# Four-block cross-attention stack with masks, gated memory fusion and MLPs

A Trainium2 kernel in raw Bass, and a series of changes to it. Each change is traced through the code, then its result is given.

The kernel keeps activations transposed in SBUF and runs norms, projections, attention and MLPs on 8 batches of 112 tokens, with most fp32 operands split into high and low F32R parts. SP streams weights and contexts through a raw ring, and GpSimd walks `WORK` in order, laying out masked queries along the way. In each `attention`, PE issues `scores`, then `turn` two steps later and `weigh` after `pvlag` steps, while ACT takes exponentials and copies transposed probabilities into `probsT`. The PSUM tiles opened by `begin_tile` rotate over three pool banks, recorded in `plan` and released through `emptied`. All cross-engine order comes from explicit semaphore counts such as `scored`, `exped`, `turned`, `probs_out` and `summed`.

## The inputs

The reference program's inputs, by name, type and shape:

~~~text
x: float32 [8, 112, 512]
ctx_1024: float32 [8, 375, 256]
pos_1xS: int32 [1, 112]
mask_BxS_ik0: int32 [8, 112]
mask_BxS2_bk0: bool [8, 375]
L0_xattn_ln_in_w: float32 [512]
L0_xattn_ln_post_attn_w: float32 [512]
L0_xattn_ln_post_cross_w: float32 [512]
L0_xattn_v_qkv: float32 [512, 1536]
L0_xattn_l_qkv: float32 [512, 1536]
L0_xattn_v_dense: float32 [512, 512]
L0_xattn_l_dense: float32 [512, 512]
L0_xattn_cq_w: float32 [512, 256]
L0_xattn_ckv_w: float32 [256, 512]
L0_xattn_cdense_w: float32 [256, 512]
L0_xattn_v_gate: float32 [512, 1376]
L0_xattn_v_up: float32 [512, 1376]
L0_xattn_v_down: float32 [1376, 512]
L0_xattn_l_gate: float32 [512, 1376]
L0_xattn_l_up: float32 [512, 1376]
L0_xattn_l_down: float32 [1376, 512]
L1_xattn_ln_q_g: float32 [512]
L1_xattn_ln_q_b: float32 [512]
L1_xattn_Wq: float32 [512, 1024]
L1_xattn_Wkv: float32 [256, 2048]
L1_xattn_Wo: float32 [1024, 512]
L1_xattn_attn_gate: float32 [1]
L1_xattn_ln_ff_g: float32 [512]
L1_xattn_ln_ff_b: float32 [512]
L1_xattn_W1: float32 [512, 2048]
L1_xattn_W2: float32 [2048, 512]
L1_xattn_ff_gate: float32 [1]
L2_xattn_W_mem: float32 [512, 256]
L2_xattn_W_gate: float32 [512, 1024]
L2_xattn_b_gate: float32 [512]
L2_xattn_norm_w: float32 [512]
L3_xattn_ln_q_g: float32 [512]
L3_xattn_ln_q_b: float32 [512]
L3_xattn_Wq: float32 [512, 1024]
L3_xattn_Wkv: float32 [256, 2048]
L3_xattn_Wo: float32 [1024, 512]
L3_xattn_attn_gate: float32 [1]
L3_xattn_ln_ff_g: float32 [512]
L3_xattn_ln_ff_b: float32 [512]
L3_xattn_W1: float32 [512, 2048]
L3_xattn_W2: float32 [2048, 512]
L3_xattn_ff_gate: float32 [1]
~~~

## The kernel

This version passes the check below. Parts that the changes do not touch are left out, as marked.

~~~python
from contextlib import ExitStack
import concourse.bass as bass
from concourse import mybir
F32 = mybir.dt.float32
F32R = mybir.dt.float32r
U8 = mybir.dt.uint8
I32 = mybir.dt.int32
ALU = mybir.AluOpType
ACT = mybir.ActivationFunctionType
AX_X = mybir.AxisListType.X
P = 128
SCRATCH = 1024
B, S, D = 8, 112, 512
T = B * S
HALF = T // 2
BPH = B // 2
KD = D // P
S2, CC, KEYS = 375, 256, 125
KC = CC // P
CH = S2 // KEYS
NH = 16
ITILES = 11
INNER = 1024
FF = 2048
BLOCKS = 8
SLOT = BLOCKS * P
RAW_RING = 3
RING = 4
BIG = 3.4028234663852886e38
LAG = 2
NPROB = 4
POOL = 3
STORED = [("qk", 8), ("v", 4), ("dense", 4), ("kv0", 1), ("cq", 1), ("cdense", 1), ("gu", 22), ("down", 11),
          ("kv1", 4), ("Wq1", 4), ("Wo1", 4), ("kv3", 4), ("ff1", 16), ("mem", 1), ("memT", 1), ("gate", 4),
          ("Wq3", 4), ("Wo3", 4), ("ff3", 16)]
STORED0 = {}
N_STORED = 0
for _name, _n in STORED:
    STORED0[_name] = N_STORED
    N_STORED += _n
PLAIN = {"mem", "memT", "gate"}
ETILES = 2 * ITILES
def mlp_chunks():
    out = []
    for i in range(ETILES):
        out.append(("gu", i))
        if i % 2:
            out.append(("down", i // 2))
    return out
def uses(name):
    n = dict(STORED)[name]
    if name == "gu":
        return [(half, m, c) for half in range(2) for m, c in mlp_chunks()]
    if name in ("ff1", "ff3", "gate"):
        return [(half, name, c) for half in range(2) for c in range(n)]
    return [(0, name, c) for c in range(n)]
def batches(kind, *bs):
    return [(0, kind, b) for b in bs]
def per_batch(L):
    return [u for b in range(2, B) for u in ((0, f"ctx{L}", b), (0, f"q{L}", b))]
def with_kv1(chunks):
    out = list(chunks)
    for c, u in enumerate(uses("kv1")):
        out.insert(out.index((1, "gu", 4 + 4 * c)), u)
    return out
WORK = (uses("qk") + batches("mself", 0, 1) + uses("v") + uses("dense") + batches("ctx0", 0, 1) +
        batches("mself", *range(2, B)) + uses("kv0") + uses("cq") + batches("mcross", 0, 1) +
        [u for b in range(2, B) for u in ((0, "ctx0", b), (0, "mcross", b))] + uses("cdense") + with_kv1(uses("gu")) +
        batches("ctx1", 0, 1) + uses("Wq1") + batches("q1", 0, 1) + uses("Wo1") + per_batch(1) + uses("kv3") +
        uses("ff1") + uses("mem") + uses("memT") + uses("gate") +
        batches("ctx3", 0, 1) + uses("Wq3") + batches("q3", 0, 1) + uses("Wo3") + per_batch(3) + uses("ff3"))
MASKINGS = ("mself", "mcross")
USES = [u for u in WORK if u[1] not in ("q1", "q3") + MASKINGS]
USES_OF = {name: uses(name) for name in ("kv0", "kv1", "kv3")}
USE_NO = {u: n for n, u in enumerate(USES)}
SPLITS = [u for u in WORK if u[1] not in PLAIN and u[1] not in MASKINGS]
SPLIT_NO = {u: n for n, u in enumerate(SPLITS)}
RING_USES = [u for u in SPLITS if u[1][:2] not in ("kv", "ct", "q1", "q3")]
RING_NO = {u: n for n, u in enumerate(RING_USES)}
VECS = ["L0_xattn_ln_in_w", "L0_xattn_ln_post_cross_w", "L0_xattn_ln_post_attn_w",
# ... lines 81 to 85 left out
NORMS = [("rms", "L0_xattn_ln_in_w", None, 1e-6), ("rms", "L0_xattn_ln_post_cross_w", None, 1e-6),
         ("rms", "L0_xattn_ln_post_attn_w", None, 1e-6),
         ("ln", "L1_xattn_ln_q_g", "L1_xattn_ln_q_b", 1e-5), ("ln", "L1_xattn_ln_ff_g", "L1_xattn_ln_ff_b", 1e-5),
         ("rms", "L2_xattn_norm_w", None, 1e-6),
         ("ln", "L3_xattn_ln_q_g", "L3_xattn_ln_q_b", 1e-5), ("ln", "L3_xattn_ln_ff_g", "L3_xattn_ln_ff_b", 1e-5)]
class PoolPlan:
    def __init__(self):
        self.n = 0
        self.count = {"act": 0, "dve": 0}
        self.tiles = {}
        self.order = []
    def add(self, key, who):
        self.count[who] += 1
        self.tiles[key] = (self.n, who, self.count[who])
        self.order.append((who, self.count[who]))
        self.n += 1
        return self.n - 1
class Attention:
    def __init__(self, name, nh, nk, group, pvgroup, mask, k_heads, v_heads, sem):
        self.name, self.nh, self.nk, self.group, self.pvgroup, self.mask = name, nh, nk, group, pvgroup, mask
        self.chunks = 1 if nk <= P else CH
        self.kw = nk // self.chunks
        self.steps = B * nh
        self.k_heads, self.v_heads = k_heads, v_heads
        self.pvlag = LAG + group + 1
        self.scored = sem(name + "_scored")
        self.maxed = sem(name + "_maxed")
        self.exped = sem(name + "_exped")
        self.recip = sem(name + "_recip")
        self.scaled = sem(name + "_scaled")
        self.turned = sem(name + "_turned")
        self.probs_out = sem(name + "_probs_out")
        self.summed = sem(name + "_summed")
        self.out = sem(name + "_out")
        self.k_high = sem(name + "_k_high")
        self.mask_in = [sem(f"{name}_mask_in{i}") for i in range(2)]
        self.masked = sem(name + "_masked")
def build(nc, xT, ctxF, ctxK, kmask, tt, ttT, pos, walls, vecs, gates, consts, outT):
    ctx = ExitStack()
    with ctx:
        place = [SCRATCH + 128]
        def at(name, shape, dt, offset):
            return nc.alloc_sbuf_tensor_at(name, shape, dt, offset=offset)
        def sb(name, shape, dt=F32):
            size = 1 if dt == U8 else 4
            for d in shape[1:]:
                size *= d
            offset = place[0]
            place[0] += -(-size // 32) * 32
            return at(name, shape, dt, offset)
        def sem(name):
            return ctx.enter_context(nc.semaphore(name))
# ... lines 138 to 140 left out
        o_h = place[0]
        kvwh = sb("kvwh", [P, 2 * FF], F32R)
        o_v = place[0]
        kvwl = sb("kvwl", [P, 2 * FF], F32R)
        qm = at("qm", [P, 2, KD, 4, S], F32, o_h)
        qmx = at("qmx", [P, 2, 2, KC, 8, S], F32R, o_h)
        vself = at("vself", [P, 2 * FF], F32, o_v)
        x = sb("x", [P, KD, T])
        o_f = place[0]
        nh_ = sb("nh", [P, KD, T], F32R)
        nl_ = sb("nl", [P, KD, T], F32R)
        ol8 = at("ol8", [P, INNER // P, T], F32R, o_f)
        fused = at("fused", [P, KD, T], F32, o_f)
        o_q = place[0]
        q1 = sb("q1", [P, INNER // P, T])
        qT = at("qT", [P, KD, T], F32, o_q)
        kT = at("kT", [P, KD, T], F32, o_q + 4 * KD * T)
        qch = at("qch", [P, KC, T], F32R, o_q)
        qcl = at("qcl", [P, KC, T], F32R, o_q + 4 * KC * T)
        kv0h = at("kv0h", [P, KC * 2 * CC], F32R, o_q + 8 * KC * T)
        kv0l = at("kv0l", [P, KC * 2 * CC], F32R, o_q + 8 * KC * T + 8 * KC * CC)
        oh8 = at("oh8", [P, INNER // P, T], F32R, o_q)
        hw = at("hw", [P, KC, T], F32, o_q)
        pc = at("pc", [P, KC, T], F32, o_q + 4 * KC * T)
        mc = at("mc", [P, KD, T], F32, o_q + 8 * KC * T)
        o_k = place[0]
        kh = sb("kh", [P, 2, 376], F32R)
        kl = sb("kl", [P, 2, 376], F32R)
        v1 = sb("v1", [P, 2, CH, 2 * P])
        ctxt = at("ctxt", [P, 4, CH * CC], F32, o_k)
        place[0] = max(place[0], o_k + 4 * 4 * CH * CC)
        o_c = place[0]
        ctxh = sb("ctxh", [P, 2, KC, 376], F32R)
        ctxl = sb("ctxl", [P, 2, KC, 376], F32R)
        ctxb = at("ctxb", [P, 2, KC, 376], F32, o_c)
        mask8 = sb("mask8", [S, 2, S2], U8)
        maskf = sb("maskf", [S, 2, S2])
        vm = sb("vm", [P, B, S])
        vml = sb("vml", [P, B, S])
        vmT = sb("vmT", [S, 2, B])
        o_s = place[0]
        scr = sb("scr", [P, 4, HALF])
        xc = sb("xc", [P, KD, HALF])
        qs = at("qs", [P, 2, 2, INNER // P, S], F32R, o_s)
        sq = sb("sq", [P, 2, HALF])
        total = sb("total", [P, HALF])
        std = sb("std", [P, HALF])
        rstd = sb("rstd", [P, HALF])
        cst = sb("cst", [P, C_END])
        vec = sb("vec", [P, len(VECS), KD])
        cosT = sb("cosT", [P, S])
        sinT = sb("sinT", [P, S])
        gate_in = sb("gate_in", [P, 4])
        gate_t = sb("gate_t", [P, 4])
        pick = sb("pick", [P, S])
        nmin = sb("nmin", [S, NPROB])
        rsum = sb("rsum", [S, NPROB])
        rinv = sb("rinv", [S, NPROB])
        eps = sb("eps", [P, 2])
        o_a = place[0]
        masked_t = sb("masked_t", [S, 2, S2])
        probs_t = sb("probs_t", [S, NPROB, S2])
        probsT_t = sb("probsT_t", [P, 2, 4 * S])
        hid_h = at("hid_h", [P, 2, HALF], F32R, o_a)
        hid_l = at("hid_l", [P, 2, HALF], F32R, o_a + 8 * HALF)
        vtmp = at("vtmp", [S, 2, D], F32, o_a)
        assert place[0] <= 229344, place[0]
        vS = vself[0:S, :].rearrange("p (b d) -> p b d", b=B)
        masked_s = [masked_t[:, i, :] for i in range(2)]
        probs = [probs_t[:, i, :] for i in range(NPROB)]
        probsT = [probsT_t[:, i, :] for i in range(2)]
        psum = ctx.enter_context(nc.psum_tensor("psum", [P, 8, 512], F32))
        def pool_bank(n):
            return psum[:, n % POOL, :]
        def s_bank(s):
            return psum[0:S, 3 + s % 2, :]
        def t_bank(g):
            return psum[:, 5 + g % 2, :]
        pv_bank = psum[:, 7, :]
        ident = cst[:, C_ID:C_ID + P]
        mean_w = cst[:, C_MEAN:C_MEAN + P]
        rot_w = cst[:, C_ROT:C_ROT + P]
        causal = cst[0:S, C_CAUSAL:C_CAUSAL + S]
        raw_in = [sem(f"raw_in{i}") for i in range(RAW_RING)]
        split_h = sem("split_h")
        split_l = sem("split_l")
        acc_step = sem("acc_step")
        acc_used = sem("acc_used")
        hid_done = sem("hid_done")
        hid_high = sem("hid_high")
        hid_low = sem("hid_low")
        nraw = sem("nraw")
# ... lines 233 to 240 left out
        ttT_in = sem("ttT_in")
        laid_out = sem("laid_out")
        pad_done = sem("pad_done")
        q_high = sem("q_high")
# ... lines 245 to 264 left out
        att_1 = Attention("cross1", NH, S2, 1, 2, "keys", 2, 4, sem)
        att_2 = Attention("memory", 1, S2, 1, 1, None, 0, 0, sem)
        att_3 = Attention("cross3", NH, S2, 1, 2, "keys", 2, 4, sem)
        ATT = {"0": att_c0, "1": att_1, "3": att_3}
# ... lines 269 to 275 left out
        def norm_done(eng, nn, half, k=KD - 1):
            eng.wait_ge(normed, turn_of[nn, half] * KD + k + 1)
        def tile_done(eng, key):
            _, who, count = plan.tiles[key]
            eng.wait_ge(emptied[who], count)
        def hcols(half):
            return slice(half * HALF, (half + 1) * HALF)
        def bcols(b):
            return slice(b * S, (b + 1) * S)
        def by_half(ms, mpc, hooks):
            seq = []
            for half in range(2):
                for m in range(ms):
                    seq.append(("tile", half, m, m // mpc))
                    seq += hooks.get((half, m), [])
            return seq
        def qk_order(hooks):
            seq = []
            for group in range(2):
                for half in range(2):
                    for m in range(4 * group, 4 * group + 4):
                        seq.append(("tile", half, m, m))
                        seq += hooks.get((group, half, m), [])
            return seq
        def parts(nn, half, **at_):
            out = {}
            for p, key in at_.items():
                out.setdefault(key, []).append(("norm", nn, half, p))
            return out
        def both(*hooks):
            out = {}
            for h in hooks:
                for key, v in h.items():
                    out[key] = out.get(key, []) + v
            return out
        SEQ = {
# ... lines 312 to 335 left out
        MLPS = ["mlp", "ff1", "ff3"]
        HIDDEN = {"mlp": ETILES, "ff1": 16, "ff3": 16}
        hid0 = {"mlp": 0, "ff1": 2 * ETILES, "ff3": 2 * ETILES + 32}
        def hid_no(name, half, m):
            return hid0[name] + half * HIDDEN[name] + m
        def mlp_out(name, half):
            return (MLPS.index(name) * 2 + half) * KD
        X_OF_NORM = {1: "dense", 2: "cdense", 3: "mlp", 4: "Wo1", 7: "Wo3"}
# ... lines 344 to 356 left out
        def norm_src(nn):
            return fused if nn == 5 else x
        RAW = [("qk",) + it[1:3] for it in SEQ["qk"] if it[0] == "tile"]
# ... lines 360 to 375 left out
        def _(pe):
            def begin_tile(key, who):
                n = plan.add(key, who)
                if n >= POOL:
                    w, count = plan.order[n - POOL]
                    pe.wait_ge(emptied[w], count)
                return n
            def product(out, pairs):
                for i, (lhsT, rhs) in enumerate(pairs):
                    last = nc.tensor.matmul(out, lhsT, rhs, start=(i == 0), stop=(i == len(pairs) - 1))
                return last
            def product3(out, quads, ready=None):
                n = len(quads)
                for i, (ah, al, bh, bl) in enumerate(quads):
                    if ready:
                        ready(i)
                    nc.tensor.matmul(out, ah, bh, start=(i == 0), stop=False)
                    nc.tensor.matmul(out, ah, bl, start=False, stop=False)
                    last = nc.tensor.matmul(out, al, bh, start=False, stop=(i == n - 1))
                return last
            def chunk(name, c, use=0):
                u = (use, name, c)
                if name in PLAIN:
                    n = USE_NO[u]
                    pe.wait_ge(raw_in[n % RAW_RING], 16 * (n // RAW_RING + 1))
                    return raw[:, n % RAW_RING, :]
                n = RING_NO[u]
                pe.wait_ge(split_l, SPLIT_NO[u] + 1)
                return wh[:, n % RING, :], wl[:, n % RING, :]
# ... lines 405 to 416 left out
            def stage(name, rhs_of, nblocks, who, mpc, ready=None, nn=None):
# ... lines 418 to 421 left out
                for j, it in enumerate(seq):
# ... lines 423 to 431 left out
                    for e in range(len(who)):
# ... lines 433 to 438 left out
                        else:
                            last = product3(out, [(w[0][:, blk[i]], w[1][:, blk[i]], *rhs_of(half, i))
                                                  for i in range(nblocks)],
                                            (lambda i, half=half: norm_done(pe, nn, half, i)) if nn is not None and first
                                            and e == 0 else None)
                        last.then_inc(tile_ready, 1)
                    if name == "qk" and True:
                        yield_qk(j)
                    if last_use[key(it)] == j:
                        chunk_last[(use, name, c)] = (tile_ready, plan.n)
            qk_seen = [0]
            def yield_qk(j):
                if qk_seen[0] >= 1:
                    rotate(qk_seen[0] - 1)
                qk_seen[0] += 1
            def mlp(name, nn):
                nt = HIDDEN[name]
                def down(half, i):
# ... lines 457 to 465 left out
                    w = chunk(u[1], u[2], u[0])
                    if i == 0 and mlp_out(name, half):
                        pe.wait_ge(acc_used, mlp_out(name, half))
                    pe.wait_ge(hid_low, g + 1)
# ... lines 470 to 480 left out
                for j, it in enumerate(items):
# ... lines 482 to 487 left out
                    for e in range(2 if name == "mlp" else 1):
                        n = begin_tile((name, half, m, e), ("act", "dve")[e])
                        blk = [slice((e * KD + k) * P, (e * KD + k + 1) * P) for k in range(KD)]
                        product3(pool_bank(n)[:, 0:HALF], [(w[0][:, blk[k]], w[1][:, blk[k]], *src[k])
                                                           for k in range(KD)],
                                 (lambda k, half=half: norm_done(pe, nn, half, k)) if m == 0 and e == 0 else None)\
                            .then_inc(tile_ready, 1)
                    if name == "mlp":
# ... lines 496 to 500 left out
            def project(a, kind, i, part):
                heads = a.k_heads if kind == "K" else a.v_heads
                b, g = i * heads // NH, i * heads % NH // heads
                width = CC if a is att_c0 else INNER
                L = a.name[-1]
                both_w = (kv0h, kv0l) if a is att_c0 else (kvwh, kvwl)
                w = [t[:, 0:KC * 2 * width].rearrange("p (k n) -> p k n", k=KC) for t in both_w]
                c = [ctxh[:, b % 2], ctxl[:, b % 2]]
                pe.wait_ge(split_l, SPLIT_NO[0, "ctx" + L, b] + 1)
# ... lines 510 to 512 left out
                if kind == "K":
                    cols = slice(g * P, (g + 1) * P)
                    last = product3(pool_bank(n)[:, 0:376], [(w[0][:, k, cols], w[1][:, k, cols], c[0][:, k, :], c[1][:, k, :])
                                                             for k in range(KC)])
                else:
                    cols = slice(width + g * 2 * P, width + (g + 1) * 2 * P)
                    for j in ((0, 1), (2,))[part]:
                        keys = slice(j * KEYS, (j + 1) * KEYS)
                        last = product3(pool_bank(n)[0:KEYS, j % 2 * 2 * P:(j % 2 + 1) * 2 * P],
                                        [(c[0][:, k, keys], c[1][:, k, keys], w[0][:, k, cols], w[1][:, k, cols])
                                         for k in range(KC)])
                last.then_inc(tile_ready, 1)
            def scores(a, s):
                b, h = s // a.nh, s % a.nh
                out = s_bank(s)[:, 0:a.nk]
                if a is att_self:
                    ops = [(qm[:, b % 2, h // 4, h % 4, :], kT[:, h // 4, bcols(b)])]
                elif a is att_c0:
                    q = [qmx[:, b % 2, i, h // 8, h % 8, :] for i in range(2)]
                    k = [t[:, s // 8 % 2, :] for t in (kh, kl)]
                    ops = [(*q, *k)]
                elif a is att_2:
                    ops = [(hw[:, k, bcols(b)], ctxb[:, b % 2, k, 0:S2]) for k in range(KC)]
                else:
                    r = slice(64 * (h % 2), 64 * (h % 2) + 64)
                    q = [qs[r, b % 2, i, h // 2, :] for i in range(2)]
                    k = [t[r, s // 2 % 2, :] for t in (kh, kl)]
                    ops = [(*q, *k)]
                if h == 0:
                    if a is att_self:
                        pe.wait_ge(rope_done, 16)
                        if b == 0:
                            tile_done(pe, ("vproj", B - 1, 1))
                        pe.wait_ge(laid_out, b + 1)
                    elif a is att_2:
                        pe.wait_ge(ctx2_in[b % 2], 16 * (b // 2 + 1))
                        tile_done(pe, ("mem", 1, 1))
                    elif a is att_c0:
                        pe.wait_ge(laid_out, B + b + 1)
                    else:
                        pe.wait_ge(split_l, SPLIT_NO[0, "q" + a.name[-1], b] + 1)
                if a.k_heads and s % a.k_heads == 0:
                    tile_done(pe, (a.name, "K", s // a.k_heads, 0))
                if s >= 2:
                    pe.wait_ge(a.maxed if a.mask else a.exped, s - 1)
                if a.k_heads:
                    product3(s_bank(s)[:, 0:376], ops).then_inc(a.scored, 1)
                else:
                    product(out, ops).then_inc(a.scored, 1)
            def turn(a, s):
                g = s // a.group
                pe.wait_ge(a.scaled, s + 1)
                if g >= 2 and s % a.group == 0:
                    pe.wait_ge(a.probs_out, g - 1)
                for c in range(a.chunks):
                    o = (s % a.group + c) * S
                    last = nc.tensor.transpose(t_bank(g)[0:a.kw, o:o + S],
                                               probs[s % NPROB][:, c * a.kw:(c + 1) * a.kw], ident[0:S, 0:S])
                last.then_inc(a.turned, 1)
            def weigh(a, s):
                b, h = s // a.nh, s % a.nh
                g = s // a.group
                pe.wait_ge(a.probs_out, g + 1)
                if a.v_heads and s % a.v_heads == 0:
                    tile_done(pe, (a.name, "V", s // a.v_heads, 1))
                if s % a.pvgroup == 0 and s >= a.pvgroup:
                    pe.wait_ge(a.out, s // a.pvgroup)
                pT = probsT[g % 2]
                if a is att_self:
                    last = nc.tensor.matmul(pv_bank[32 * (h % 4):32 * (h % 4) + 32, 0:S], vS[:, b, 32 * h:32 * h + 32],
                                            pT[0:S, (h % 4) * S:(h % 4 + 1) * S], start=True, stop=True)
                elif a is att_c0:
                    j = h // 2
                    o = 32 * (j % 4)
                    for c in range(CH):
                        last = nc.tensor.matmul(pv_bank[o:o + 32, h % 2 * S:(h % 2 + 1) * S], v1[0:KEYS, b % 2, c, 32 * j:32 * j + 32],
                                                pT[0:KEYS, c * S:(c + 1) * S], start=(c == 0), stop=(c == CH - 1))
                elif a is att_2:
                    pe.wait_ge(ctxt_in[b % 4], 16 * (b // 4 + 1))
                    for e in range(KC):
                        last = product(pv_bank[:, e * S:(e + 1) * S],
                                       [(ctxt[0:KEYS, b % 4, c * CC + e * P:c * CC + (e + 1) * P], pT[0:KEYS, c * S:(c + 1) * S])
                                        for c in range(CH)])
                else:
                    o, ov = 64 * (h % 2), 64 * (h % 4)
                    for c in range(CH):
                        last = nc.tensor.matmul(pv_bank[o:o + 64, 0:S], v1[0:KEYS, s // 4 % 2, c, ov:ov + 64],
                                                pT[0:KEYS, c * S:(c + 1) * S], start=(c == 0), stop=(c == CH - 1))
                last.then_inc(a.summed, 1)
            def attention(a):
                for s in range(a.steps + a.pvlag):
                    if s < a.steps:
                        scores(a, s)
                        for unit in projected(a, s):
                            project(a, *unit)
                    if 0 <= s - LAG < a.steps:
                        turn(a, s - LAG)
                    if s >= a.pvlag:
                        weigh(a, s - a.pvlag)
            pe.wait_ge(cst_in, 16)
            pe.wait_ge(onehot_done, 1)
# ... lines 614 to 617 left out
            def nhl(half, i):
                return nh_[:, i, hcols(half)], nl_[:, i, hcols(half)]
            def rotate(i):
                pe.wait_ge(raw_qk, i + 1)
                n = begin_tile(("rot", i), "dve")
                nc.tensor.matmul(pool_bank(n)[:, 0:HALF], rot_w, scr[:, i % 2, :],
                                 start=True, stop=True).then_inc(tile_ready, 1)
# ... lines 625 to 627 left out
            for b in range(B):
                for e in range(2):
                    n = begin_tile(("vproj", b, e), ("act", "dve")[e])
                    quads = []
                    for k in range(KD):
# ... lines 633 to 641 left out
            for unit in projected(att_c0, -1):
                project(att_c0, *unit)
            stage("cq", nhl, KD, ("dve",), 2, nn=1)
            attention(att_c0)
            stage("cdense", nhl, KC, ("dve",), 4, ready=lambda half, m: pe.wait_ge(att_c0.out, att_c0.steps // 8))
            mlp("mlp", 2)
            for L, a, nq, nf in ((1, att_1, 3, 4), (3, att_3, 6, 7)):
# ... lines 649 to 655 left out
                if L == 1:
                    stage("mem", lambda half, i: x[:, i, hcols(half)], KD, ("act",), 2,
                          ready=lambda half, m: pe.wait_ge(acc_used, mlp_out("ff1", half) + KD))
                    attention(att_2)
                    stage("memT", lambda half, i: pc[:, i, hcols(half)], KC, ("act",), 4,
                          ready=lambda half, m: pe.wait_ge(att_2.out, B))
                    stage("gate", lambda half, i: (x if i < KD else mc)[:, i % KD, hcols(half)], 8, ("act",), 1,
                          ready=lambda half, m: tile_done(pe, ("memT", 1, KD - 1)))
        @block.scalar
        def _(act):
            given = [0]
            def empty(key):
                n, who, count = plan.tiles[key]
                given[0] += 1
                assert who == "act" and count == given[0]
                act.wait_ge(tile_ready, n + 1)
                return pool_bank(n)
            def norm_part(nn, half, part):
                kind, wname, bname, e = NORMS[nn]
                if part == "s":
                    for k in range(KD):
# ... lines 677 to 681 left out
                        else:
                            tile_done(act, ("mean", nn, half))
                        if i >= 2:
                            act.wait_ge(sq_used, i - 1)
                        src = norm_src(nn)[:, k, hcols(half)] if kind == "rms" else xc[:, k, :]
                        nc.scalar.activation(sq[:, i % 2, :], src, ACT.Square).then_inc(sq_ready, 1)
                elif part == "v":
# ... lines 689 to 691 left out
                    nc.scalar.activation(std[:, :], bank[:, 0:HALF], ACT.Sqrt,
                                         bias=eps[:, 0:1] if e == 1e-6 else eps[:, 1:2]).then_inc(emptied["act"], 1)
                elif part == "f" and nn != 5:
                    for k in range(KD):
                        act.wait_ge(nraw, split_turn[nn, half] * KD + k + 1)
# ... lines 697 to 699 left out
                        else:
                            ins = nc.scalar.copy(nh_[:, k, hcols(half)], xc[:, k, :])
                        ins.then_inc(nhigh, 1)
            def stage(name, each):
                for it in SEQ[name]:
                    if it[0] == "norm":
                        norm_part(*it[1:])
                    elif each:
                        each(it[1], it[2])
            def context(a, b):
                if a is att_2:
                    act.dma_start(ctxb[:, b % 2, :, 0:S2], ctxF[b]).then_inc(ctx2_in[b % 2], 16)
                elif a.mask == "keys":
                    if b >= 2:
                        act.wait_ge(a.masked, b - 1)
                    act.dma_start(mask8[:, b % 2, :], kmask[b].partition_broadcast(S)).then_inc(a.mask_in[b % 2], 16)
            def project(a, kind, i, part):
                if kind == "K":
# ... lines 718 to 720 left out
                    if i >= 2:
                        act.wait_ge(a.scored, a.k_heads * (i - 1))
                    nc.scalar.copy(kh[:, i % 2, :], bank[:, 0:376]).then_inc(a.k_high, 1)
                    return
                bank = empty((a.name, kind, i, part))
                if i >= 2:
                    act.wait_ge(a.summed, a.v_heads * (i - 1))
                w = (2, 1)[part] * 2 * P
                dst = v1[0:KEYS, i % 2, 2 * part:2 * part + (2, 1)[part], :]
                nc.scalar.copy(dst.rearrange("p c n -> p (c n)"), bank[0:KEYS, 0:w]).then_inc(emptied["act"], 1)
            def attention(a):
                for s in range(a.steps + LAG):
                    if s < a.steps:
                        act.wait_ge(a.maxed, s + 1)
                        if s >= NPROB:
                            act.wait_ge(a.turned, s - NPROB + 1)
                        src = masked_s[s % 2][:, 0:a.nk] if a.mask else s_bank(s)[:, 0:a.nk]
                        nc.scalar.activation(probs[s % NPROB][:, 0:a.nk], src, ACT.Exp, scale=-1.0,
                                             bias=nmin[:, s % NPROB:s % NPROB + 1],
                                             accum_out=rsum[:, s % NPROB:s % NPROB + 1]).then_inc(a.exped, 1)
                        for unit in projected(a, s):
                            project(a, *unit)
                        if a.mask == "keys" and s % NH == NH - 1 and s // NH + 2 < B:
                            context(a, s // NH + 2)
                        if a is att_2 and s + 2 < B:
                            context(a, s + 2)
                    t = s - LAG
                    if t >= 0 and t % a.group == a.group - 1:
                        g = t // a.group
                        act.wait_ge(a.turned, t + 1)
                        if g >= 2:
                            act.wait_ge(a.summed, (g - 1) * a.group)
                        w = max(a.group, a.chunks) * S
                        nc.scalar.copy(probsT[g % 2][0:a.kw, 0:w], t_bank(g)[0:a.kw, 0:w]).then_inc(a.probs_out, 1)
                        if a is att_2 and 2 <= g and g + 2 < B:
                            key_major(g + 2)
            def key_major(b):
                act.dma_start(ctxt[0:KEYS, b % 4, :], ctxK[b]).then_inc(ctxt_in[b % 4], 16)
            act.dma_start(x[:, :, :], xT).then_inc(x_in, 16)
            act.dma_start(vec[:, :, :], vecs).then_inc(vec_in, 16)
            act.dma_start(gate_in[:, :], gates.partition_broadcast(P)).then_inc(gate_in_s, 16)
            act.wait_ge(eps_done, 2)
            act.wait_ge(gate_in_s, 16)
            nc.scalar.activation(gate_t[:, :], gate_in[:, :], ACT.Tanh).then_inc(gate_done, 1)
            for i, dst in enumerate((cosT, sinT)):
                bank = empty(("table", i))
                nc.scalar.copy(dst[:, :], bank[:, 0:S]).then_inc(emptied["act"], 1)
            stage("qk", None)
            act.wait_ge(vmT_done, 2)
            for b in range(B):
                bank = empty(("vproj", b, 0))
                if b >= 2:
                    tile_done(act, ("vproj", b - 2, 1))
                nc.scalar.activation(vtmp[:, b % 2, :], bank[0:S, :], ACT.Copy,
                                     scale=vmT[:, 0, b:b + 1]).then_inc(emptied["act"], 1)
            attention(att_self)
            stage("dense", None)
            for unit in projected(att_c0, -1):
                project(att_c0, *unit)
            def cq(half, m):
                n = plan.tiles["cq", half, m][0]
                act.wait_ge(tile_ready, n + 1)
                nc.scalar.mul(qch[:, m, hcols(half)], pool_bank(n)[:, 0:HALF], -0.25).then_inc(q_high, 1)
            stage("cq", cq)
            attention(att_c0)
            for b in range(2):
                context(att_1, b)
            stage("cdense", None)
            def hidden(name):
                nt = HIDDEN[name]
                def high(g, src):
                    if name == "mlp":
                        act.wait_ge(hid_done, g + 1)
                    if g >= 2:
                        act.wait_ge(acc_step, g - 1)
                    nc.scalar.copy(hid_h[:, g % 2, :], src).then_inc(hid_high, 1)
                def each(half, m):
                    g = hid_no(name, half, m)
                    if name == "mlp" and m >= 1:
                        high(g - 1, scr[:, 2 + (g - 1) % 2, :])
                    bank = empty((name, half, m, 0))
# ... lines 802 to 807 left out
                    else:
                        if g >= 2:
                            act.wait_ge(hid_low, g - 1)
                        nc.scalar.activation(scr[:, g % 2, :], bank[:, 0:HALF], ACT.Gelu).then_inc(emptied["act"], 1)
                        tile_done(act, (name, half, m, 0))
                        high(g, scr[:, g % 2, :])
                return each
            stage("mlp", hidden("mlp"))
            for L, a in ((1, att_1), (3, att_3)):
                for unit in projected(a, -1):
                    project(a, *unit)
                def wq(half, m, L=L):
                    bank = empty((f"Wq{L}", half, m))
                    nc.scalar.mul(q1[:, m, hcols(half)], bank[:, 0:HALF], -0.125).then_inc(emptied["act"], 1)
                stage(f"Wq{L}", wq)
                attention(a)
                if L == 1:
                    for b in range(2):
                        context(att_2, b)
                    act.wait_ge(att_1.summed, att_1.steps)
                    for b in range(4):
                        key_major(b)
                stage(f"Wo{L}", None)
                stage(f"ff{L}", hidden(f"ff{L}"))
                if L == 1:
                    def memp(half, m):
                        bank = empty(("mem", half, m))
                        nc.scalar.mul(hw[:, m, hcols(half)], bank[:, 0:HALF], -float(D) ** -0.5).then_inc(emptied["act"], 1)
                    stage("mem", memp)
                    attention(att_2)
                    act.wait_ge(att_1.masked, B)
                    for b in range(2):
                        context(att_3, b)
                    def memt(half, m):
                        bank = empty(("memT", half, m))
                        nc.scalar.copy(mc[:, m, hcols(half)], bank[:, 0:HALF]).then_inc(emptied["act"], 1)
                    stage("memT", memt)
                    def fgate(half, m):
                        i = half * KD + m
                        bank = empty(("gate", half, m))
                        if i >= 2:
                            act.wait_ge(fused_done, i - 1)
                        nc.scalar.activation(scr[:, i % 2, :], bank[:, 0:HALF], ACT.Sigmoid,
                                             bias=vec[:, VECS.index("L2_xattn_b_gate"), m:m + 1])\
                            .then_inc(emptied["act"], 1)
                    stage("gate", fgate)
        @block.vector
        def _(dve):
            given = [0]
            links = [0]
            def link(ins):
                links[0] += 1
                ins.then_inc(chain, 1)
                return links[0]
            def empty(key):
                n, who, count = plan.tiles[key]
                given[0] += 1
                assert who == "dve" and count == given[0]
                dve.wait_ge(tile_ready, n + 1)
                return pool_bank(n)
            def sum_free(nn, half, what):
                j = sum_no[nn, half, what] - 2
                if j >= 0:
                    dve.wait_ge(tile_ready, plan.tiles[sums[j]][0] + 1)
# ... lines 872 to 930 left out
            def stage(name, each):
                for it in SEQ[name]:
                    if it[0] == "norm":
                        norm_part(*it[1:])
                    elif each:
                        each(it[1], it[2])
# ... lines 937 to 947 left out
            def out_group(a, p):
                dve.wait_ge(a.summed, (p + 1) * a.pvgroup)
                s = p * a.pvgroup
                b, h = s // a.nh, s % a.nh
# ... lines 952 to 968 left out
            def project(a, kind, i, part):
                if kind == "V":
                    return
                bank = empty((a.name, kind, i, part))
                dve.wait_ge(a.k_high, i + 1)
                nc.vector.tensor_sub(kl[:, i % 2, :], bank[:, 0:376], kh[:, i % 2, :].bitcast(F32))\
                    .then_inc(emptied["dve"], 1)
# ... lines 976 to 1093 left out
            def dense(half, m):
                xs = x[:, m, hcols(half)]
                out = scr[:, m % 2, :]
                t = experts("dense", half, m, 1.0, out)
                dve.wait_ge(chain, link(nc.vector.tensor_add(xs, xs, out)))
                nc.vector.tensor_add(xs, xs, t).then_inc(emptied["dve"], 1)
            stage("dense", dense)
            for unit in projected(att_c0, -1):
                project(att_c0, *unit)
            def cq(half, m):
                i = half * KC + m
                bank = empty(("cq", half, m))
                dve.wait_ge(q_high, i + 1)
                nc.vector.scalar_tensor_tensor(qcl[:, m, hcols(half)], bank[:, 0:HALF], -0.25,
                                               qch[:, m, hcols(half)].bitcast(F32), ALU.mult, ALU.subtract)\
                    .then_inc(emptied["dve"], 1)
# ... lines 1110 to 1114 left out
                def low(g, src):
                    dve.wait_ge(hid_high, g + 1)
                    nc.vector.tensor_sub(hid_l[:, g % 2, :], src, hid_h[:, g % 2, :].bitcast(F32)).then_inc(hid_low, 1)
# ... lines 1118 to 1161 left out
                    def fuse(half, m):
                        i = half * KD + m
                        cols = hcols(half)
                        tile_done(dve, ("gate", half, m))
                        t = scr[:, 2 + i % 2, :]
                        dve.wait_ge(chain, link(nc.vector.tensor_mul(t, scr[:, i % 2, :], mc[:, m, cols])))
                        nc.vector.tensor_add(fused[:, m, cols], t, x[:, m, cols]).then_inc(fused_done, 1)
                    stage("gate", fuse)
        @block.gpsimd
        def _(pool):
            def projected_all(a, b):
                return 1 + max(plan.tiles[a.name, "K", (b + 1) * NH // a.k_heads - 1, 0][0],
                               plan.tiles[a.name, "V", (b + 1) * NH // a.v_heads - 1, 1][0])
            def slot(u):
# ... lines 1176 to 1187 left out
                if name[:3] == "ctx":
# ... lines 1189 to 1191 left out
                    if c < 2 and a is att_3:
                        pool.wait_ge(att_2.scored, B)
                    if c >= 2:
                        pool.wait_ge(tile_ready, projected_all(a, c - 2))
# ... lines 1196 to 1212 left out
            def lay_out(u):
# ... lines 1214 to 1219 left out
                else:
                    if b == 0:
                        pool.wait_ge(att_self.summed, att_self.steps)
                    tile_done(pool, ("cq", b // BPH, 1))
                    if b >= 2:
# ... lines 1225 to 1227 left out
                for dst, src, col in work:
                    last = nc.gpsimd.tensor_scalar(dst, src, cst[:, col:col + 1], None, ALU.mult)
                last.then_inc(laid_out, 1)
            pool.wait_ge(cst_in, 16)
            for u in WORK:
# ... lines 1233 to 1243 left out
        def _(sp):
# ... lines 1245 to 1248 left out
            for n, (use, name, c) in enumerate(USES):
# ... lines 1250 to 1255 left out
                if name[:3] == "ctx":
                    src = ctxF[c].rearrange("p k n -> p (k n)")
                    sp.dma_start(raw[:, n % RAW_RING, 0:KC * S2], src).then_inc(raw_in[n % RAW_RING], 16)
                else:
                    sp.dma_start(raw[:, n % RAW_RING, :], walls[STORED0[name] + c]).then_inc(raw_in[n % RAW_RING], 16)
# ... lines 1261 to 1264 left out
def kernel(**inputs):
# ... lines 1266 to 1268 left out
    def get(name):
        return np.asarray(inputs[name])
    def blocks(w, m):
        k_tiles = -(-w.shape[0] // P)
        out = np.zeros((k_tiles, P, P), w.dtype)
        part = w[:, m * P:(m + 1) * P]
        for k in range(k_tiles):
            rows = part[k * P:(k + 1) * P]
            out[k, :rows.shape[0], :rows.shape[1]] = rows
        return list(out)
    def v(name):
        return get(name)
    walls = np.zeros((N_STORED, P, SLOT), np.float32)
    def put(name, c, blist):
        for i, blk in enumerate(blist):
            walls[STORED0[name] + c][:, i * P:(i + 1) * P] = blk
    def put_tiles(name, ms, mpc, weights):
        for m in range(ms):
            if m % mpc == 0:
                acc = []
            for w in weights:
                acc += blocks(w, m)
            if m % mpc == mpc - 1 or m == ms - 1:
                put(name, m // mpc, acc)
    def out_blocks(w, k):
        out = np.zeros((P, D), w.dtype)
        rows = w[k * P:(k + 1) * P]
        out[:rows.shape[0]] = rows
        return [out[:, m * P:(m + 1) * P] for m in range(KD)]
# ... lines 1298 to 1322 left out
    def rows_first(w):
        k = w.shape[0] // P
        return np.ascontiguousarray(w.reshape(k, P, w.shape[1]).transpose(1, 0, 2).reshape(P, -1))
# ... lines 1326 to 1339 left out
    emb = np.tile(freqs, (1, P // 16))
# ... lines 1341 to 1369 left out
    args = [nc.dram_tensor(f"in_{n}", a.shape, mybir.dt.from_np(a.dtype), kind="ExternalInput").ap()
            for n, a in arrays.items()]
    out = nc.dram_tensor("outT", [P, KD, T], F32, kind="ExternalOutput").ap()
# ... lines 1373 to 1377 left out
~~~

## The check

Each version is built for the chip and then run in the instruction-level simulator with its race detector on. The run must end, and the outputs must be finite and agree with the reference within bounds. A version can fail by a data race (a PSUM bank conflict among them), a semaphore race, a deadlock, NaN or inf, wrong values, a read of memory that it has not written, or a refusal by the build. The simulator fills memory that was never written with NaN and refuses most reads of bytes that still belong to an earlier tile.

## Change 1, to the kernel above

~~~diff
--- before.py
+++ after.py
@@ -29,6 +29,7 @@
 BIG = 3.4028234663852886e38
 LAG = 2
 NPROB = 4
+NTURN = 3
 POOL = 3
 STORED = [("qk", 8), ("v", 4), ("dense", 4), ("kv0", 1), ("cq", 1), ("cdense", 1), ("gu", 22), ("down", 11),
           ("kv1", 4), ("Wq1", 4), ("Wo1", 4), ("kv3", 4), ("ff1", 16), ("mem", 1), ("memT", 1), ("gate", 4),
@@ -200,7 +201,7 @@
         o_a = place[0]
         masked_t = sb("masked_t", [S, 2, S2])
         probs_t = sb("probs_t", [S, NPROB, S2])
-        probsT_t = sb("probsT_t", [P, 2, 4 * S])
+        probsT_t = sb("probsT_t", [P, NTURN, 4 * S])
         hid_h = at("hid_h", [P, 2, HALF], F32R, o_a)
         hid_l = at("hid_l", [P, 2, HALF], F32R, o_a + 8 * HALF)
         vtmp = at("vtmp", [S, 2, D], F32, o_a)
@@ -208,7 +209,7 @@
         vS = vself[0:S, :].rearrange("p (b d) -> p b d", b=B)
         masked_s = [masked_t[:, i, :] for i in range(2)]
         probs = [probs_t[:, i, :] for i in range(NPROB)]
-        probsT = [probsT_t[:, i, :] for i in range(2)]
+        probsT = [probsT_t[:, i, :] for i in range(NTURN)]
         psum = ctx.enter_context(nc.psum_tensor("psum", [P, 8, 512], F32))
         def pool_bank(n):
             return psum[:, n % POOL, :]
@@ -577,7 +578,7 @@
                     tile_done(pe, (a.name, "V", s // a.v_heads, 1))
                 if s % a.pvgroup == 0 and s >= a.pvgroup:
                     pe.wait_ge(a.out, s // a.pvgroup)
-                pT = probsT[g % 2]
+                pT = probsT[g % NTURN]
                 if a is att_self:
                     last = nc.tensor.matmul(pv_bank[32 * (h % 4):32 * (h % 4) + 32, 0:S], vS[:, b, 32 * h:32 * h + 32],
                                             pT[0:S, (h % 4) * S:(h % 4 + 1) * S], start=True, stop=True)
@@ -748,10 +749,10 @@
                     if t >= 0 and t % a.group == a.group - 1:
                         g = t // a.group
                         act.wait_ge(a.turned, t + 1)
-                        if g >= 2:
-                            act.wait_ge(a.summed, (g - 1) * a.group)
+                        if g >= NTURN:
+                            act.wait_ge(a.summed, (g - NTURN + 1) * a.group)
                         w = max(a.group, a.chunks) * S
-                        nc.scalar.copy(probsT[g % 2][0:a.kw, 0:w], t_bank(g)[0:a.kw, 0:w]).then_inc(a.probs_out, 1)
+                        nc.scalar.copy(probsT[g % NTURN][0:a.kw, 0:w], t_bank(g)[0:a.kw, 0:w]).then_inc(a.probs_out, 1)
                         if a is att_2 and 2 <= g and g + 2 < B:
                             key_major(g + 2)
             def key_major(b):
~~~

The change gives `probsT` a third slot, indexes it by `g % NTURN` in `weigh` and in the ACT copy, and relaxes the `a.summed` wait before that copy. Two things are to be checked: whether each `probsT` slot is overwritten only after the `weigh` matmuls reading it have finished, and whether `key_major(g + 2)` is issued only after batch `g - 2` has been read from `ctxt`.

The last matmul of each `weigh` step increments `a.summed`. The copy for group `g` refills the `probsT` slot that group `g - 3` used, and that group's steps are finished when `a.summed` is `(g - 2) * a.group`. The new wait asks for `(g - NTURN + 1) * a.group`, the same number, so the three `probsT` slots hold.

`att_2` has one head and group 1, so step, group and batch coincide. `ctxt` holds four batches at `b % 4`, and `key_major(g + 2)` overwrites batch `g - 2`, whose `weigh` raises `a.summed` to `g - 1`. At `g` equal to 2, `if g >= NTURN:` is false, and the waits of that ACT iteration name only `a.maxed` and `a.turned`, the last being `act.wait_ge(a.turned, t + 1)` at 3.

`pvlag` is 2 + 1 + 1 = 4, so PE iteration 4 issues `scores(4)`, `turn(2)`, then `weigh(0)`. The third `turned` increment comes from `turn(2)`, ahead of `weigh(0)`. The DMA of batch 4 into `ctxt` slot 0 is unordered against the matmuls of `weigh(0)` reading it. From `g` equal to 3 on, the wait is one count short.

Verdict: it fails with a data race.

Result: the version failed with a data race.

~~~text
RaceCondition: Single-core race (core 0)
WRITE(ctxt_76) without proper synchronization with prior op READ(ctxt_76) which is PE instruction #7556, but this WRITE is only synchronized with PE instructions through #7555. The current op is SDMA packets on HWDGE queue of Activation (qActDynamicHW) engines 0,1,2,3,4 (#22 on engine 0).
Prior Instruction I-10336 :  PE Matmult wait:S[ctxt_in0]>=16 out=[dt.float32@psum_set+3584:[[4096, 128], [1, 112]]] in=[dt.float32@probsT_t_105_set:[[1344, 125], [1, 112]], dt.float32@ctxt_76_set:[[3072, 125], [1, 128]]] start_tensor_calc=True stop_tensor_calc=False tile_size=(128, 128) tile_position=(0, 0) 
[cut]
~~~

## Change 2, to the kernel above

~~~diff
--- before.py
+++ after.py
@@ -29,6 +29,7 @@
 BIG = 3.4028234663852886e38
 LAG = 2
 NPROB = 4
+NTURN = 3
 POOL = 3
 STORED = [("qk", 8), ("v", 4), ("dense", 4), ("kv0", 1), ("cq", 1), ("cdense", 1), ("gu", 22), ("down", 11),
           ("kv1", 4), ("Wq1", 4), ("Wo1", 4), ("kv3", 4), ("ff1", 16), ("mem", 1), ("memT", 1), ("gate", 4),
@@ -200,7 +201,7 @@
         o_a = place[0]
         masked_t = sb("masked_t", [S, 2, S2])
         probs_t = sb("probs_t", [S, NPROB, S2])
-        probsT_t = sb("probsT_t", [P, 2, 4 * S])
+        probsT_t = sb("probsT_t", [P, NTURN, 4 * S])
         hid_h = at("hid_h", [P, 2, HALF], F32R, o_a)
         hid_l = at("hid_l", [P, 2, HALF], F32R, o_a + 8 * HALF)
         vtmp = at("vtmp", [S, 2, D], F32, o_a)
@@ -208,7 +209,7 @@
         vS = vself[0:S, :].rearrange("p (b d) -> p b d", b=B)
         masked_s = [masked_t[:, i, :] for i in range(2)]
         probs = [probs_t[:, i, :] for i in range(NPROB)]
-        probsT = [probsT_t[:, i, :] for i in range(2)]
+        probsT = [probsT_t[:, i, :] for i in range(NTURN)]
         psum = ctx.enter_context(nc.psum_tensor("psum", [P, 8, 512], F32))
         def pool_bank(n):
             return psum[:, n % POOL, :]
@@ -577,7 +578,7 @@
                     tile_done(pe, (a.name, "V", s // a.v_heads, 1))
                 if s % a.pvgroup == 0 and s >= a.pvgroup:
                     pe.wait_ge(a.out, s // a.pvgroup)
-                pT = probsT[g % 2]
+                pT = probsT[g % NTURN]
                 if a is att_self:
                     last = nc.tensor.matmul(pv_bank[32 * (h % 4):32 * (h % 4) + 32, 0:S], vS[:, b, 32 * h:32 * h + 32],
                                             pT[0:S, (h % 4) * S:(h % 4 + 1) * S], start=True, stop=True)
@@ -748,12 +749,12 @@
                     if t >= 0 and t % a.group == a.group - 1:
                         g = t // a.group
                         act.wait_ge(a.turned, t + 1)
-                        if g >= 2:
-                            act.wait_ge(a.summed, (g - 1) * a.group)
+                        if g >= NTURN:
+                            act.wait_ge(a.summed, (g - NTURN + 1) * a.group)
                         w = max(a.group, a.chunks) * S
-                        nc.scalar.copy(probsT[g % 2][0:a.kw, 0:w], t_bank(g)[0:a.kw, 0:w]).then_inc(a.probs_out, 1)
-                        if a is att_2 and 2 <= g and g + 2 < B:
-                            key_major(g + 2)
+                        nc.scalar.copy(probsT[g % NTURN][0:a.kw, 0:w], t_bank(g)[0:a.kw, 0:w]).then_inc(a.probs_out, 1)
+                        if a is att_2 and NTURN <= g and g - NTURN + 4 < B:
+                            key_major(g - NTURN + 4)
             def key_major(b):
                 act.dma_start(ctxt[0:KEYS, b % 4, :], ctxK[b]).then_inc(ctxt_in[b % 4], 16)
             act.dma_start(x[:, :, :], xT).then_inc(x_in, 16)
~~~

The change makes `probsT` three slots deep, relaxes the `a.summed` wait to match, and issues `key_major(g - NTURN + 4)` from `g` equal to `NTURN` on. Two things are to be checked: whether that wait covers the last read of the `ctxt` slot that `key_major` refills, and whether every batch's `ctxt_in` count is reached without a cycle of waits between ACT and `weigh`.

For `att_2` the group is 1 and there is one head, so step, group and batch are one number. `key_major(g - NTURN + 4)` loads batch `g + 1` into `ctxt` slot `(g + 1) % 4`, last read by `weigh(g - 3)`, whose final matmul raises `a.summed` to `g - 2`. ACT has just waited for `(g - NTURN + 1) * a.group`, which is `g - 2`. Matmuls finish in program order and a DMA's waits are met on the issuing sequencer, as the Trainium skill's "TensorE: Matmul & The Clock Gate" and "DMA: Bandwidth & Descriptors" state. In every attention `(g - NTURN + 1) * a.group` counts the steps through group `g - 3`, so the same wait frees `probsT` slot `g % 3`.

`range(4)` issues batches 0 to 3. `g` from 3 to 6 satisfies `g - NTURN + 4 < B` and issues 4 to 7, so each `ctxt_in` semaphore gets two increments of 16, matching `16 * (b // 4 + 1)`. For batches 4 to 7, `key_major(b)` follows the copy of group `b - 1`. `weigh(b)` already awaits `a.probs_out` at `b + 1`, from the later copy of group `b`. The load is thus issued ahead of a copy that `weigh` needs anyway, and no cycle is added.

Verdict: it passes the check.

Result: the version passed the check.

## Change 3, to the kernel above

~~~diff
--- before.py
+++ after.py
@@ -541,14 +541,12 @@
                 if h == 0:
                     if a is att_self:
                         pe.wait_ge(rope_done, 16)
-                        if b == 0:
-                            tile_done(pe, ("vproj", B - 1, 1))
-                        pe.wait_ge(laid_out, b + 1)
+                        tile_done(pe, ("vproj", B - 1, 1))
                     elif a is att_2:
                         pe.wait_ge(ctx2_in[b % 2], 16 * (b // 2 + 1))
                         tile_done(pe, ("mem", 1, 1))
                     elif a is att_c0:
-                        pe.wait_ge(laid_out, B + b + 1)
+                        tile_done(pe, ("cq", 1, 1))
                     else:
                         pe.wait_ge(split_l, SPLIT_NO[0, "q" + a.name[-1], b] + 1)
                 if a.k_heads and s % a.k_heads == 0:
~~~

The change replaces the per-batch `laid_out` waits in `scores` by waits on the last `vproj` tile for `att_self` and on the last `cq` tile for `att_c0`. Two things are to be checked: whether GpSimd's writes of `qm` are ordered before the `att_self` matmuls that read them, and whether the writes of `qmx` are ordered before the `att_c0` matmuls that read them.

`qm` has two batch slots, read by `scores` as `qm[:, b % 2, h // 4, h % 4, :]`, with 4 by 4 = 16 heads per batch. GpSimd fills a slot in `lay_out` and signals it by `last.then_inc(laid_out, 1)`. Batch 2 reuses slot 0, so its write belongs after the 16 scores of batch 0. In `WORK`, batches 0 and 1 of `mself` stand before `uses("v")`, which the `vproj` tiles need, and batch 2 stands after it. The new line waits for `("vproj", B - 1, 1)`, a tile that DVE empties before the first score of `att_self` starts, since `scores` awaits it already at `b` equal to 0.

At step 32 that wait is therefore long met, as is `rope_done`. The remaining wait of the step, `a.maxed` or `a.exped` at 31, counts work on earlier scores and counts no layout. The matmul for batch 2 reads `qm` slot 0 unordered against GpSimd's write of the new queries there.

`att_c0` holds a second fault: `lay_out` itself waits on a `cq` tile, `tile_done(pool, ("cq", b // BPH, 1))`, before it writes `qmx`, so PE awaiting `("cq", 1, 1)` is not placed after those writes. `attention(att_self)` is issued earlier, so the `qm` race is met first.

Verdict: it fails with a data race.

Result: the version failed with a data race.

~~~text
RaceCondition: Single-core race (core 0)
READ(qm_54) without proper synchronization with prior op WRITE(qm_54) which is Pool instruction #50, but this READ is only synchronized with Pool instructions through #37.
Prior Instruction I-26405 :  PL TensorScalarPtr wait:S[self_scored]>=16 out=[dt.float32@qm_54_set:[[3584, 128], [448, 4], [1, 112]]] in=[dt.float32@qT_63_set+224:[[3584, 128], [896, 4], [1, 112]], dt.float32@cst_92_set+755:[[767, 128], [1, 1]]] op0=AluOpType.mult reverse0=False op1=AluOpType.bypass reverse1=False apply_transpose=False is_tensor_scalar_addr=False is_scalar_tensor_tensor=False is_tensor_tensor_scan=False negate_second_output=False 
[cut]
~~~
